# Winograd convolution stage: tap matmuls and the hand-over of the middle products, worked in two row halves

A Trainium2 kernel in raw Bass, reviewed for correctness before it was run.

## The reference

~~~python
import numpy as np
import jax
import jax.numpy as jnp
def _softmax(x, axis=-1):
    return jax.nn.softmax(x, axis=axis)
def _gelu(x):
    return jax.nn.gelu(x, approximate=True)
def _silu(x):
    return jax.nn.silu(x)
def _sigmoid(x):
    return jax.nn.sigmoid(x)
def _layernorm(x, axis=-1, eps=1e-5):
    m = jnp.mean(x, axis=axis, keepdims=True)
    v = jnp.var(x, axis=axis, keepdims=True)
    return (x - m) / jnp.sqrt(v + eps)
def _scatter_add(tgt, idx, src, axis=0):
    return tgt.at[idx].add(src)
def _segment_sum(src, seg, n):
    return jax.ops.segment_sum(src, seg, n)
kernel_name = 'mk_conv_preact_d2_conv_nchw128_1a9ae1'
def setup_inputs(seed: int = 0):
    np.random.seed(seed)
    _w = jnp.asarray
    def _rec_inputs():
        import jax
        import jax.numpy as jnp
        _gk = jax.random.key(seed)
        x = 7.22e-05 + 1 * jax.random.normal(jax.random.fold_in(_gk, 1), (16, 128, 64, 64), jnp.float32)
        return x
    x = _rec_inputs()
    def _L0_conv_setup():
        import jax, jax.numpy as jnp
        import numpy as np
        INPUT_BITS = 8
        OUT_PREC_BITS = 8
        OUT_RANGE_BITS = 4
        VMAX = 0.6
        CUR_SCALE = 0.01
        CUBIC = 0.1
        KH, KW = (3, 3)
        SH, SW = (1, 1)
        PAD = 1
        WP = 4
        B, CIN, COUT, F, T = (16, 128, 128, 64, 64)
        def dac(x):
            levels = 2.0 ** (INPUT_BITS - 1) - 1.0
            return jnp.round(jnp.clip(x, -1.0, 1.0) * levels) / levels * VMAX
        def adc(y):
            step = 2.0 ** (-OUT_PREC_BITS)
            qmax = 2.0 ** OUT_RANGE_BITS
            return jnp.clip(jnp.round(y * CUR_SCALE / step) * step, -qmax, qmax)
        def unfold2d(v, kh, kw, sh, sw):
            _, _, Tin, Fin = v.shape
            Tp = (Tin - kh) // sh + 1
            Fp = (Fin - kw) // sw + 1
            rows = []
            for i in range(kh):
                cols = []
                for j in range(kw):
                    cols.append(v[:, :, i:i + (Tp - 1) * sh + 1:sh, j:j + (Fp - 1) * sw + 1:sw])
                rows.append(jnp.stack(cols, axis=-1))
            return jnp.stack(rows, axis=-2)
        key = jax.random.key(seed)
        k1, k2, k3, k4 = jax.random.split(key, 4)
        return {'x': jax.random.normal(k1, (B, CIN, F, T), dtype=jnp.float32), 'g_pos': jax.random.uniform(k2, (WP - 1, COUT, CIN, KH, KW), dtype=jnp.float32), 'g_neg': jax.random.uniform(k3, (WP - 1, COUT, CIN, KH, KW), dtype=jnp.float32), 'bias': jax.random.normal(k4, (COUT,), dtype=jnp.float32), 'input_factor': jnp.float32(1.0), 'output_factor': jnp.float32(0.05)}
    _L0_conv_all = _L0_conv_setup()
    _L0_conv_in = {k: v for k, v in _L0_conv_all.items() if k in ('g_pos', 'g_neg', 'bias', 'input_factor', 'output_factor', )}
    del _L0_conv_all
    def _L1_conv_setup():
        import jax, jax.numpy as jnp
        import numpy as np
        BS, C, H, W = (4, 128, 64, 64)
        IC = C // 2
        key = jax.random.key(seed)
        k0, k1, k2, k3, k4, k5 = jax.random.split(key, 6)
        s_in = 1.0 / np.sqrt(C)
        s_ic = 1.0 / np.sqrt(IC)
        return {'x': jax.random.normal(k0, (BS, C, H, W), dtype=jnp.float32), 'Wq': jax.random.normal(k1, (IC, C), dtype=jnp.float32) * s_in, 'Wk': jax.random.normal(k2, (IC, C), dtype=jnp.float32) * s_in, 'Wv': jax.random.normal(k3, (IC, C), dtype=jnp.float32) * s_in, 'B': jax.random.normal(k4, (IC, IC), dtype=jnp.float32) * 0.02, 'Wm': jax.random.normal(k5, (C, IC), dtype=jnp.float32) * s_ic}
    _L1_conv_all = _L1_conv_setup()
    _L1_conv_in = {k: v for k, v in _L1_conv_all.items() if k in ('Wq', 'Wk', 'Wv', 'B', 'Wm', )}
    del _L1_conv_all
    return {
        "x": x,
        "L0_conv_g_pos": _L0_conv_in["g_pos"],
        "L0_conv_g_neg": _L0_conv_in["g_neg"],
        "L0_conv_bias": _L0_conv_in["bias"],
        "L0_conv_input_factor": _L0_conv_in["input_factor"],
        "L0_conv_output_factor": _L0_conv_in["output_factor"],
        "L1_conv_Wq": _L1_conv_in["Wq"],
        "L1_conv_Wk": _L1_conv_in["Wk"],
        "L1_conv_Wv": _L1_conv_in["Wv"],
        "L1_conv_B": _L1_conv_in["B"],
        "L1_conv_Wm": _L1_conv_in["Wm"],
    }
def reference(x, L0_conv_g_pos, L0_conv_g_neg, L0_conv_bias, L0_conv_input_factor, L0_conv_output_factor, L1_conv_Wq, L1_conv_Wk, L1_conv_Wv, L1_conv_B, L1_conv_Wm):
    import jax
    import jax.numpy as jnp
    def _L0_conv_ref(x, g_pos, g_neg, bias, input_factor, output_factor):
        import jax, jax.numpy as jnp
        import numpy as np
        INPUT_BITS = 8
        OUT_PREC_BITS = 8
        OUT_RANGE_BITS = 4
        VMAX = 0.6
        CUR_SCALE = 0.01
        CUBIC = 0.1
        KH, KW = (3, 3)
        SH, SW = (1, 1)
        PAD = 1
        WP = 4
        B, CIN, COUT, F, T = (16, 128, 128, 64, 64)
        def dac(x):
            levels = 2.0 ** (INPUT_BITS - 1) - 1.0
            return jnp.round(jnp.clip(x, -1.0, 1.0) * levels) / levels * VMAX
        def adc(y):
            step = 2.0 ** (-OUT_PREC_BITS)
            qmax = 2.0 ** OUT_RANGE_BITS
            return jnp.clip(jnp.round(y * CUR_SCALE / step) * step, -qmax, qmax)
        def unfold2d(v, kh, kw, sh, sw):
            _, _, Tin, Fin = v.shape
            Tp = (Tin - kh) // sh + 1
            Fp = (Fin - kw) // sw + 1
            rows = []
            for i in range(kh):
                cols = []
                for j in range(kw):
                    cols.append(v[:, :, i:i + (Tp - 1) * sh + 1:sh, j:j + (Fp - 1) * sw + 1:sw])
                rows.append(jnp.stack(cols, axis=-1))
            return jnp.stack(rows, axis=-2)
        v = dac(x * input_factor)
        v = jnp.swapaxes(v, -2, -1)
        v = jnp.pad(v, ((0, 0), (0, 0), (PAD, PAD), (PAD, PAD)))
        patches = unfold2d(v, KH, KW, SH, SW)
        fv = patches + CUBIC * patches ** 3
        g = g_pos - g_neg
        outs = [jnp.einsum('bctfyx,ocyx->btfo', fv, g[i]) for i in range(WP - 1)]
        mem_out = adc(outs[-1])
        for i, bit in enumerate(reversed(range(WP - 1))):
            mem_out = mem_out + adc(outs[i]) * 2.0 ** bit
        mem_out = mem_out * output_factor
        result = mem_out + bias
        return jnp.transpose(result, (0, 3, 2, 1))
    def _L1_conv_ref(x, Wq, Wk, Wv, B, Wm):
        import jax, jax.numpy as jnp
        import numpy as np
        BS, C, H, W = (4, 128, 64, 64)
        IC = C // 2
        bs, c, h, w = x.shape
        xf = x.reshape(bs, c, h * w)
        q = jnp.einsum('jc,bct->bjt', Wq, xf)
        k = jnp.einsum('jc,bct->bjt', Wk, xf)
        v = jnp.einsum('jc,bct->bjt', Wv, xf)
        ek = jnp.exp(k)
        eB = jnp.exp(B)
        num = jnp.einsum('ji,bit->bjt', eB, ek * v)
        den = jnp.einsum('ji,bit->bjt', eB, ek)
        out = q * (num / den)
        out = jnp.einsum('oj,bjt->bot', Wm, out)
        return out.reshape(bs, c, h, w)
    def _gn(v, G=32, eps=1e-5):
        B_, C_, H_, W_ = v.shape
        g = v.reshape(B_, G, C_ // G, H_, W_)
        m = jnp.mean(g, axis=(2, 3, 4), keepdims=True)
        s = jnp.var(g, axis=(2, 3, 4), keepdims=True)
        return ((g - m) / jnp.sqrt(s + eps)).reshape(v.shape)
    def _ln_c(v, eps=1e-6):
        m = jnp.mean(v, axis=1, keepdims=True)
        s = jnp.var(v, axis=1, keepdims=True)
        return (v - m) / jnp.sqrt(s + eps)
    def _ln_t(v, eps=1e-5):
        m = jnp.mean(v, axis=-1, keepdims=True)
        s = jnp.var(v, axis=-1, keepdims=True)
        return (v - m) / jnp.sqrt(s + eps)
    def _to_tokens(v):
        B_, C_, H_, W_ = v.shape
        return v.reshape(B_, C_, H_ * W_).transpose(0, 2, 1)
    def _from_tokens(t, like):
        B_, C_, H_, W_ = like.shape
        return t.transpose(0, 2, 1).reshape(B_, C_, H_, W_)
    x = x + _L0_conv_ref(_gn(x), L0_conv_g_pos, L0_conv_g_neg, L0_conv_bias, L0_conv_input_factor, L0_conv_output_factor)
    x = x + _L1_conv_ref(_gn(x), L1_conv_Wq, L1_conv_Wk, L1_conv_Wv, L1_conv_B, L1_conv_Wm)
    return x
_drawn_inputs = setup_inputs
def setup_inputs(seed=0):
    import zlib
    import numpy as np
    out = dict(_drawn_inputs(seed))
    spreads = {}
    factors = {'L0_conv_g_pos': 7.296, 'L0_conv_g_neg': 7.311, 'L1_conv_B': 8.0}
    for name, (base, spread) in spreads.items():
        noise = np.random.default_rng([zlib.crc32(name.encode()), seed]).standard_normal(out[name].shape)
        drawn = base * np.exp(spread * noise) if base else spread * noise
        out[name] = jnp.asarray(drawn.astype(out[name].dtype))
    for name, factor in factors.items():
        out[name] = (out[name] * factor).astype(out[name].dtype)
    return out
~~~

## The kernel before

This version passed the check below.

Parts that the change does not touch are left out, as marked.

~~~python
from contextlib import ExitStack
import concourse.bass as bass
from concourse import mybir
ALU = mybir.AluOpType
ACT = mybir.ActivationFunctionType
F32 = mybir.dt.float32
F16 = mybir.dt.float16
I16 = mybir.dt.int16
P = 128
B, H, W = 16, 64, 64
NP = 3
IC = 64
GROUP = 4
EPS = 1e-5
ROWS = 16
NG = H // ROWS
PX = ROWS * W
HALF = PX // 2
TP = ROWS // 2
STEPS = NG * NP
LAYER2 = 4
LAST_ORDER = (("keys_values", 0), ("keys_values", 1), ("sums", 0), ("keys_values", 2), ("sums", 1),
              ("keys_values", 3), ("queries", 0), ("sums", 2), ("queries", 1), ("sums", 3), ("queries", 2),
              ("mix", 0), ("queries", 3), ("mix", 1), ("mix", 2), ("mix", 3))
UNSPLIT = 2
LEVELS = 127.0
C = 0.6 / LEVELS
ALPHA = 0.1 * C * C
KAPPA = 1023.0 / (LEVELS + ALPHA * LEVELS ** 3)
WSCALE = 64.0
STEP = 2.0 ** -8
ADC = C * 0.01 / STEP / (KAPPA * WSCALE)
CLIP = 16.0 / STEP
ROUND = 1.5 * 2.0 ** 23
ROOT = (KAPPA * ALPHA) ** 0.5
def conv_layers_kernel(nc, x, g_pos, g_neg, bias, in_factor, out_factor, Wq, Wk, Wv, Bm, Wm, out):
    x_v = x.rearrange("b c h w -> c b (h w)")
    out_v = out.rearrange("b c h w -> c b (h w)")
    gp_v = g_pos.rearrange("i o c y x -> o i (c y x)")
    gn_v = g_neg.rearrange("i o c y x -> o i (c y x)")
    ctx = ExitStack()
    with ctx:
        def sb(name, shape, dt=F32):
            return ctx.enter_context(nc.sbuf_tensor(name, shape, dt))
        def sem(name):
            return ctx.enter_context(nc.semaphore(name))
        xs = [sb(f"xs{i}", [P, H * W]) for i in range(2)]
        x1 = sb("x1", [P, 2, H * W])
        fh = sb("fh", [P, H + 2, W], F16)
        fl = sb("fl", [P, H + 2, W], F16)
        T = [sb(f"T{i}", [P, 2, 4, H // 2, W], F16) for i in range(2)]
        TH = [t[:, 0] for t in T]
        TL = [t[:, 1] for t in T]
        WH = sb("WH", [P, NP, 3, 4, P], F16)
        WL = sb("WL", [P, NP, 3, 4, P], F16)
        lv = [sb(f"lv{i}", [P, PX]) for i in range(2)]
        q16 = [sb(f"q16{i}", [P, PX], I16) for i in range(2)]
        nn = sb("nn", [P, PX], F16)
        m2 = sb("m2", [P, HALF])
        uall = sb("uall", [P, NP, PX], I16)
        u = [uall[:, i, :] for i in range(NP)]
        nn2 = u[0].bitcast(F16)
        zf = sb("zf", [P, HALF])
# ... lines 64 to 82 left out
        sbb = work("sb", F16, HALF)
        wm32 = m2[:, 0:P]
        def two(name, shape):
            return [sb(f"{name}{i}", shape) for i in range(2)]
# ... lines 87 to 109 left out
        CK = P * 9
# ... lines 111 to 115 left out
        pairs = [ctx.enter_context(nc.psum_tensor(f"pair{i}", [P, 2, HALF], F32)) for i in range(3)]
        L = [ctx.enter_context(nc.psum_tensor(f"L{i}", [P, HALF], F32)) for i in range(2)]
        banks = [[t[:, :] for t in L]] + [[t[:, 0, :], t[:, 1, :]] for t in pairs]
        loaded = [sem(f"loaded{g}") for g in range(NG)]
        stored = [sem(f"stored{g}") for g in range(NG)]
# ... lines 121 to 136 left out
        small_done = sem("small_done")
        mid_ready = sem("mid_ready")
        m2_copied = sem("m2_copied")
        mid_mixed = sem("mid_mixed")
        conv_ready = sem("conv_ready")
# ... lines 142 to 191 left out
        def turn_bank(n):
            return L[n - 6][:, :] if n in (6, 7) else pairs[min(n, 5) // 2][:, min(n, 5) % 2, :]
        def winograd_rows(eng, f, t, g, which=range(4)):
            d = [f[:, g * ROWS + k:g * ROWS + k + ROWS - 1:2, :] for k in range(4)]
            rows = slice(g * TP, (g + 1) * TP)
            for k in which:
                a, b, op = ((0, 2, ALU.subtract), (1, 2, ALU.add), (2, 1, ALU.subtract), (3, 1, ALU.subtract))[k]
                last = eng.tensor_tensor(t[:, k, rows, :], d[a], d[b], op)
            return last
        block = ctx.enter_context(nc.Block())
        def integers(image, q):
# ... lines 203 to 205 left out
        def phases(eng, phase):
            phase(0, 0, (False, False, True, True))
            phase(1, 1, (False, True, True, True))
            with eng.Fori(2, B - 3, 2) as p:
                phase(p, 0, (True, True, True, True))
                phase(p + 1, 1, (True, True, True, True))
            phase(B - 2, 0, (True, True, True, True))
            phase(B - 1, 1, (True, True, True, False))
            phase(B, 0, (True, True, False, False))
        @block.sync
        def _(sp):
            def load(image, parity, g):
                cols = slice(g * PX, (g + 1) * PX)
                sp.dma_start(xs[parity][:, cols].rearrange("p (a n) -> p a n", a=1),
                             x_v[:, bass.ds(image, 1), cols]).then_inc(loaded[g], 16)
            def store(image, parity, k):
                sp.wait_ge(second_done, nth(image, NG, k))
                cols = slice(k * PX, (k + 1) * PX)
                sp.dma_start(out_v[:, bass.ds(image, 1), cols],
                             x1[:, parity, cols].rearrange("p (a n) -> p a n", a=1)
                             ).then_inc(stored[k], 16)
            load(0, 0, 0)
# ... lines 228 to 248 left out
                if nxt:
                    if prev:
                        sp.wait_ge(first_done, nth(p - 1, NG, NG - 1))
                    else:
                        sp.wait_ge(stats_in[0], NG)
                    load(p + 1, 1 - parity, NG - 1)
                for g in range(NG):
                    if nxt and g < NG - 1 and not (isinstance(p, int) and p + 2 >= B):
                        sp.wait_ge(first_done, nth(p, NG, g))
                        load(p + 2, parity, g)
                    if prev:
                        store(p - 1, 1 - parity, g)
            phases(sp, phase)
            for k in range(NG):
                sp.wait_ge(stored[k], 16 * B)
        @block.tensor
        def _(pe):
            def turn_plane(i):
                if i:
                    pe.wait_ge(w_diff, i)
                else:
                    pe.wait_ge(w_diff0, 1)
                if i == NP - 1:
                    pe.wait_ge(gvar[0], 1)
                d = gp[:, i * CK:(i + 1) * CK].rearrange("p (c y x) -> p y x c", y=3, x=3)
                one, half, minus = ident[:, :], halves[:, 0, :], halves[:, 1, :]
                for y in range(3):
                    n = i * 3 + y
                    if n == 8:
                        pe.wait_ge(w_done, 6)
                    for j, terms in enumerate((((0, one),), ((0, half), (2, half), (1, half)),
                                               ((0, half), (2, half), (1, minus)), ((2, one),))):
                        for k, (x, eye) in enumerate(terms):
                            last = nc.tensor.matmul(turn_bank(n)[:, j * P:(j + 1) * P], d[:, y, x], eye,
                                                    start=k == 0, stop=k == len(terms) - 1)
                    last.then_inc(w_turned, 1)
            def turn_small():
                pe.wait_ge(small_loaded, 16 * 7)
                pe.wait_ge(w_done, 9)
                nc.tensor.transpose(L[0][:, 0:P], wqk_in, ident[:, :])
                nc.tensor.transpose(L[0][:, P:P + IC], wv_in[0:IC, :], ident[0:IC, 0:IC])
                nc.tensor.transpose(L[1][:, 0:P], bm_in, ident[:, :])
                nc.tensor.transpose(L[1][:, P:2 * P], wm_in, ident[:, :]).then_inc(small_turned, 1)
            def taps(out, plane, parity, g, j, fresh):
                rows = slice(g * TP, (g + 1) * TP)
                out = out.rearrange("p (t w) -> p t w", w=W)
                for y, lo, hi in ((1, 0, W), (0, 1, W), (2, 0, W - 1)):
                    wh, wl = WH[:, plane, y, j, :], WL[:, plane, y, j, :]
                    th, tl = (t[parity][:, j, rows, y - 1 + lo:y - 1 + hi] for t in (TH, TL))
                    to = out[:, :, lo:hi]
                    nc.tensor.matmul(to, wh, th, start=fresh and y == 1, stop=False, skip_group_check=True)
                    nc.tensor.matmul(to, wh, tl, start=False, stop=False, skip_group_check=True)
                    last = nc.tensor.matmul(to, wl, th, start=False, stop=y == 2, skip_group_check=True)
                return last
            def middle(p, parity, n, j, first_image):
                g, i = divmod(n, NP)
                if j == 1:
                    if i == 0 and first_image and g == 0:
                        pe.wait_ge(first_rows, 1)
                    elif i == 0:
                        pe.wait_ge(th_ready, nth(p, NG, g))
                        pe.wait_ge(tl_ready, nth(p, NG, g))
                    if first_image and g == 0:
                        pe.wait_ge(w_done, 3 * (i + 1))
                    else:
                        pe.wait_ge(rounded, nth(p, STEPS, n - 3))
                last = taps(pairs[n % 3][:, j - 1, :], i, parity, g, j, True)
                if j == 2:
                    last.then_inc(mid_ready, 1)
            def outer(p, parity, n, j):
                g, i = divmod(n, NP)
                if j == 0:
                    if isinstance(p, int) and p == 0 and n == 0:
                        pe.wait_ge(th_ready, 1)
                        pe.wait_ge(tl_ready, 1)
                    pe.wait_ge(mid_mixed, nth(p, STEPS, n))
                last = taps(pairs[n % 3][:, j // 3, :], i, parity, g, j, False)
                if j == 3:
                    last.then_inc(conv_ready, 1)
            def group_stats(which, image):
                pe.wait_ge(spread[which], nth(image, 1, 0))
                nc.tensor.matmul(L[which][:, 0:GROUP + 1], gsum[:, :], gin[which][:, :],
                                 start=True, stop=True).then_inc(grouped[which], 1)
            def project(bank, cols, w, parts=range(3)):
                high, low = (t[:, cols * IC:(cols + 1) * IC] for t in wqkv)
                for m in parts:
                    lhsT, rhs = ((high, zh[w]), (low, zh[w]), (high, zl[w]))[m]
                    for h in range(2):
                        last = nc.tensor.matmul(bank[h * IC:(h + 1) * IC, :], lhsT,
                                                rhs[:, h * HALF:(h + 1) * HALF], start=m == 0,
                                                stop=m == 2, skip_group_check=True)
                return last
            def keys_values(image, k, w, nxt):
                pe.wait_ge(zh_ready, nth(image, NG, k))
                if k and not w:
                    pe.wait_ge(second_done, nth(image, NG, k - 1))
                if isinstance(image, int) and image == 0 and k == 0:
                    pe.wait_ge(small_done, 1)
                if k == 0 and nxt:
                    pe.wait_ge(gvar[0], nth(image, 1, 0, -2))
                if w:
                    pe.wait_ge(rounded, STEPS * B)
                project(banks[w][0], 1, w, (0, 1))
                project(banks[w][1], 2, w, (0, 1))
                if isinstance(image, int) and image == B - 1 and k % 2 == 0:
                    pe.wait_ge(last_zl, k // 2 + 1)
                elif isinstance(image, int) and image == B - 1:
                    pe.wait_ge(zl_ready, nth(image, 2 * NG, k))
                else:
                    pe.wait_ge(zl_ready, nth(image, 2 * NG, 2 * k + 1))
                project(banks[w][0], 1, w, (2,))
                project(banks[w][1], 2, w, (2,)).then_inc(kv_ready, 1)
            def numerator_denominator(image, k, w):
                pe.wait_ge(exp_ready, nth(image, NG, k))
                nc.tensor.matmul(banks[w][0], eb2[:, :], ek[w], start=True, stop=True)
                pe.wait_ge(ekv_ready, nth(image, NG, k))
                nc.tensor.matmul(banks[w][1], eb2[:, :], ekv[w], start=True, stop=True).then_inc(nd_ready, 1)
            def queries(image, k, w):
                pe.wait_ge(rec_ready, nth(image, NG, k))
                project(banks[w][0], 0, w).then_inc(q_ready, 1)
            def mix(image, k, w):
                pe.wait_ge(o_low, nth(image, NG, k - UNSPLIT if w else k))
                for h, src in ((0, sa[w]), (1, sbb[w])):
                    out = banks[w][1 - h]
                    nc.tensor.matmul(out, wmh[:, :], src, start=True, stop=False)
                    last = nc.tensor.matmul(out, wml[h][:, :], src, start=False, stop=True)
                last.then_inc(mix_ready, 1)
            def mix_unsplit(image, k, w):
                if k == 0:
                    pe.wait_ge(wm_ready, 2)
                pe.wait_ge(o_ready, nth(image, NG, k))
                for h in range(2):
                    half = slice(h * IC, (h + 1) * IC)
                    last = nc.tensor.matmul(banks[w][1 - h], wm32[half, :], rec[w][half, :], start=True, stop=True)
                last.then_inc(mix_ready, 1)
            def phase(p, parity, images):
                prev2, prev, cur, nxt = images
                first_image = isinstance(p, int) and p == 0
                for n in range(STEPS):
                    k, late = divmod(n - LAYER2, 2)
                    second = prev and cur and n >= LAYER2
                    if n == 0:
                        have, o = prev, (p - 1, 1 - parity, STEPS - 1)
                    else:
                        have, o = cur, (p, parity, n - 1)
# ... lines 394 to 417 left out
                if not cur:
                    for stage, k in LAST_ORDER:
                        if stage == "keys_values":
                            keys_values(p - 1, k, k, False)
                        elif stage == "sums":
                            numerator_denominator(p - 1, k, k)
                        elif stage == "queries":
                            queries(p - 1, k, k)
                        elif k < UNSPLIT:
                            mix_unsplit(p - 1, k, k)
                        else:
                            mix(p - 1, k, k)
            pe.wait_ge(consts_made, 1)
            group_stats(0, 0)
            turn_plane(0)
            turn_plane(1)
            phases(pe, phase)
        @block.scalar
        def _(act):
            def high_weights(i):
                for y in range(3):
                    n = 3 * i + y
                    act.wait_ge(w_turned, n + 1)
                    nc.scalar.activation(WH[:, i, y, :, :].rearrange("p j o -> p (j o)"), turn_bank(n),
                                         ACT.Identity, scale=WSCALE).then_inc(w_high, 1)
            def small_weights():
                act.wait_ge(small_turned, 1)
                nc.scalar.activation(wqkv[0][:, :], L[0][:, 0:3 * IC], ACT.Identity, scale=WSCALE)
                nc.scalar.activation(wmh[:, :], L[1][:, P:2 * P], ACT.Identity, scale=WSCALE).then_inc(small_high, 1)
                act.wait_ge(zeroed, 2)
                for h in range(2):
                    d = slice(h * IC, (h + 1) * IC)
                    nc.scalar.activation(eb2[d, d], L[1][d, d], ACT.Exp).then_inc(b_exp, 1)
            def level(image, parity, q):
                if q == 0:
                    act.wait_ge(scale_ready, nth(image, 1, 0))
                b = q % 2
                if not (isinstance(image, int) and image == 0 and q < 2):
                    act.wait_ge(quantised, nth(image, NG, q - 2))
                nc.scalar.activation(q16[b][:, :], xs[parity][:, q * PX:(q + 1) * PX], ACT.Identity,
                                     bias=bi1[:, :], scale=sc1[:, :]).then_inc(leveled, 1)
            def cubic(image, q):
                b = q % 2
                act.wait_ge(quantised, nth(image, NG, q))
                if not (isinstance(image, int) and image == 0 and q < 2):
                    act.wait_ge(fl_ready, nth(image, NG, q - 2))
                    act.wait_ge(fh_ready, nth(image, NG, q - 2))
                nc.scalar.activation(lv[b][:, :], integers(image, q), ACT.Square, scale=ROOT
                                     ).then_inc(squared, 1)
            def copy_m2(p, n, first_image):
                act.wait_ge(mid_ready, nth(p, STEPS, n))
                if not first_image or n >= 1:
                    act.wait_ge(mid_mixed, nth(p, STEPS, n - 1))
                nc.scalar.copy(m2[:, :], pairs[n % 3][:, 1, :]).then_inc(m2_copied, 1)
            def adc_round(p, n, first_image):
                i = n % NP
                act.wait_ge(conv_ready, nth(p, STEPS, n))
                if not first_image or n >= NP:
                    act.wait_ge(first_done, nth(p, NG, n // NP - 1))
                nc.scalar.activation(u[i].rearrange("p (t e w) -> p e t w", e=2, w=W),
                                     pairs[n % 3][:, :, :].rearrange("p e (t w) -> p e t w", w=W),
                                     ACT.Identity, scale=ADC).then_inc(rounded, 1)
            def add_bias(p, parity, g):
                xg = xs[parity][:, g * PX:(g + 1) * PX]
                nc.scalar.activation(xg, xg, ACT.Identity, bias=bcol[:, :]).then_inc(biased, 1)
            def z_high(image, parity, k, w):
                if k == 0:
                    act.wait_ge(z_scale, nth(image, 1, 0))
                if not w:
                    act.wait_ge(q_ready, nth(image, NG, k - 1))
                nc.scalar.activation(zh[w], x1[:, parity, k * PX:(k + 1) * PX], ACT.Identity,
                                     bias=bi2[:, :], scale=rs[1][:, :]).then_inc(zh_ready, 1)
            def exponent(image, k, w):
                act.wait_ge(kv_ready, nth(image, NG, k))
                nc.scalar.activation(ek[w], banks[w][0], ACT.Exp, scale=1.0 / WSCALE).then_inc(exp_ready, 1)
            def gated_high(image, k, w):
                act.wait_ge(o_ready, nth(image, NG, k))
                nc.scalar.copy(sa[w][0:IC, :], rec[w][0:IC, :])
                nc.scalar.copy(sbb[w][IC:P, :], rec[w][IC:P, :]).then_inc(o_high, 1)
            def phase(p, parity, images):
                prev2, prev, cur, nxt = images
                first_image = isinstance(p, int) and p == 0
                for n in range(STEPS):
                    k, late = divmod(n - LAYER2, 2)
                    second = prev and cur and n >= LAYER2
                    if cur:
                        copy_m2(p, n, first_image)
                    if first_image and n == 0:
                        high_weights(NP - 1)
                        level(0, 0, 3)
                        cubic(0, 3)
                    if first_image and n == 1:
                        small_weights()
                    if prev and cur and n in (3, 5, 7, 9):
                        z_high(p - 1, 1 - parity, (n - 3) // 2, 0)
                    if second:
                        gated_high(p - 1, k, 0) if late else exponent(p - 1, k, 0)
# ... lines 515 to 522 left out
                    if n == 0 and prev:
                        adc_round(p - 1, STEPS - 1, False)
                    elif n > 0 and n != 7 and cur:
                        adc_round(p, n - 1, first_image)
                    if nxt and n in (5, 11):
                        cubic(p + 1, (n - 5) // 2)
                if not cur and prev:
# ... lines 530 to 533 left out
                    for k in range(UNSPLIT, NG):
                        gated_high(p - 1, k, k)
            act.wait_ge(factors_loaded, 16 * 3)
            nc.scalar.activation(inf[:, :], inf[:, :], ACT.Identity, scale=LEVELS).then_inc(factor_scaled, 1)
            act.wait_ge(consts_made, 1)
            level(0, 0, 0)
            level(0, 0, 1)
# ... lines 541 to 545 left out
            cubic(0, 2)
            phases(act, phase)
        @block.vector
        def _(dve):
# ... lines 550 to 557 left out
            def small_low():
# ... lines 559 to 564 left out
                for h in range(2):
                    rows = slice(h * IC, (h + 1) * IC)
                    last = nc.vector.scalar_tensor_tensor(out=wml[h][rows, :], in0=L[1][rows, P:2 * P], scalar=WSCALE,
                                                          in1=wmh[rows, :], op0=ALU.mult, op1=ALU.subtract)
                last.then_inc(small_done, 1)
            def channel_stats(which, src, image, g):
                st = st12[which]
                for h in range(2):
                    c = 2 * g + h
                    last = nc.vector.bn_stats(st[:, c, :], src[:, c * HALF:(c + 1) * HALF])
                last.then_inc(stats_in[which], 1)
                if g == NG - 1:
                    waits_apart(dve, (stats_in[which], nth(image, NG, NG - 1)))
                    nc.vector.bn_aggr(mv[which][:, :], st[:, :, :].rearrange("p a b -> p (a b)")
                                      ).then_inc(aggregated[which], 1)
            def group_moments(which, image):
                dve.wait_ge(grouped[which], nth(image, 1, 0))
                nc.vector.bn_stats(gst[which][:, :], L[which][:, 0:GROUP]).then_inc(gstats[which], 1)
                waits_apart(dve, (gstats[which], nth(image, 1, 0)))
                nc.vector.bn_aggr(gmv[which][:, :], gst[which][:, :]).then_inc(gmean[which], 1)
                dve.wait_ge(gmean[which], nth(image, 1, 0))
                nc.vector.tensor_scalar(gv[which][:, :], L[which][:, GROUP:GROUP + 1], 1.0 / GROUP, gmv[which][:, 1:2],
                                        ALU.mult, ALU.add).then_inc(gvar[which], 1)
            def stats_x(image, parity, g):
                dve.wait_ge(loaded[g], nth(image, 16, 15))
                channel_stats(0, xs[parity], image, g)
            def quantise(image, q):
                b = q % 2
                dve.wait_ge(leveled, nth(image, NG, q))
                nc.vector.tensor_scalar(integers(image, q), q16[b][:, :], LEVELS, -LEVELS, ALU.min, ALU.max
                                        ).then_inc(quantised, 1)
            def split_f(image, q):
                b = q % 2
                dve.wait_ge(squared, nth(image, NG, q))
                nc.vector.scalar_tensor_tensor(out=lv[b][:, :], in0=lv[b][:, :], scalar=KAPPA,
                                               in1=integers(image, q), op0=ALU.add, op1=ALU.mult
                                               ).then_inc(f_ready, 1)
                dve.wait_ge(f_ready, nth(image, NG, q))
                if q == 0 and not (isinstance(image, int) and image == 0):
                    dve.wait_ge(th_ready, nth(image, NG, NG - 1, 1))
                    dve.wait_ge(fl_ready, nth(image, NG, NG - 1, 1))
                rows = slice(1 + q * ROWS, 1 + (q + 1) * ROWS)
                nc.vector.tensor_scalar(fh[:, rows, :], lv[b][:, :].rearrange("p (r w) -> p r w", w=W),
                                        ROUND, ROUND, ALU.add, ALU.subtract).then_inc(fh_ready, 1)
            def rows_high(image, parity, g):
                dve.wait_ge(fh_ready, nth(image, NG, min(g + 1, NG - 1)))
                if not (isinstance(image, int) and image < 2):
                    dve.wait_ge(conv_ready, nth(image, STEPS, STEPS - 1, 2))
                winograd_rows(nc.vector, fh, TH[parity], g).then_inc(th_ready, 1)
            def rows_low(image, parity, g):
                dve.wait_ge(fl_ready, nth(image, NG, min(g + 1, NG - 1)))
                if not (isinstance(image, int) and image < 2):
                    dve.wait_ge(conv_ready, nth(image, STEPS, STEPS - 1, 2))
                winograd_rows(nc.vector, fl, TL[parity], g).then_inc(tl_ready, 1)
            def mix_middle(p, n):
                pair, m = pairs[n % 3], m2
                dve.wait_ge(m2_copied, nth(p, STEPS, n))
                nc.vector.tensor_tensor(pair[:, 1, :], pair[:, 0, :], m[:, :], ALU.subtract)
                nc.vector.tensor_tensor(pair[:, 0, :], pair[:, 0, :], m[:, :], ALU.add).then_inc(mid_mixed, 1)
            def combine_planes(p, g):
                dve.wait_ge(rounded, nth(p, STEPS, NP * g + 1))
                nc.vector.tensor_scalar(uall[:, 0:2, :], uall[:, 0:2, :], CLIP, -CLIP, ALU.min, ALU.max
                                        ).then_inc(clipped, 1)
                dve.wait_ge(clipped, nth(p, NG, g))
                nc.vector.scalar_tensor_tensor(out=u[1], in0=u[0], scalar=2.0, in1=u[1],
                                               op0=ALU.mult, op1=ALU.add).then_inc(summed, 1)
            def first_residual(p, parity, g):
                cols = slice(g * PX, (g + 1) * PX)
                dve.wait_ge(rounded, nth(p, STEPS, NP * g + 2))
                nc.vector.tensor_scalar(u[2], u[2], CLIP, -CLIP, ALU.min, ALU.max).then_inc(clipped_last, 1)
                dve.wait_ge(summed, nth(p, NG, g))
                dve.wait_ge(clipped_last, nth(p, NG, g))
                nc.vector.tensor_tensor(u[1], u[1], u[2], ALU.add).then_inc(combined, 1)
                dve.wait_ge(combined, nth(p, NG, g))
                dve.wait_ge(biased, nth(p, NG, g))
                if g == 0 and not (isinstance(p, int) and p < 2):
                    for k in range(NG):
                        dve.wait_ge(stored[k], nth(p, 16, 15, 2))
                nc.vector.scalar_tensor_tensor(out=x1[:, parity, cols], in0=u[1], scalar=fin[:, :],
                                               in1=xs[parity][:, cols], op0=ALU.mult, op1=ALU.add
                                               ).then_inc(first_done, 1)
            def stats_x1(p, parity, g):
                dve.wait_ge(first_done, nth(p, NG, g))
                channel_stats(1, x1[:, parity, :], p, g)
            def weighted_values(image, k, w):
                dve.wait_ge(exp_ready, nth(image, NG, k))
                nc.vector.scalar_tensor_tensor(out=ekv[w], in0=banks[w][1], scalar=1.0 / WSCALE, in1=ek[w],
                                               op0=ALU.mult, op1=ALU.mult).then_inc(ekv_ready, 1)
            def ratio(image, k, w):
                dve.wait_ge(nd_ready, nth(image, NG, k))
                nc.vector.reciprocal(rec[w], banks[w][0]).then_inc(rec_ready, 1)
                dve.wait_ge(rec_ready, nth(image, NG, k))
                nc.vector.tensor_tensor(rec[w], banks[w][1], rec[w], ALU.mult).then_inc(ratio_ready, 1)
            def gate(image, k, w):
                dve.wait_ge(q_ready, nth(image, NG, k))
                dve.wait_ge(ratio_ready, nth(image, NG, k))
                nc.vector.scalar_tensor_tensor(out=rec[w], in0=banks[w][0], scalar=1.0 / WSCALE, in1=rec[w],
                                               op0=ALU.mult, op1=ALU.mult).then_inc(o_ready, 1)
            def gated_low(image, k, w):
                dve.wait_ge(o_high, nth(image, NG, k - UNSPLIT if w else k))
# ... lines 665 to 667 left out
            def second_residual(image, parity, k, w):
                dve.wait_ge(mix_ready, nth(image, NG, k))
                for h in range(2):
                    xh = x1[:, parity, (2 * k + h) * HALF:(2 * k + h + 1) * HALF]
                    last = nc.vector.scalar_tensor_tensor(out=xh, in0=banks[w][1 - h], scalar=1.0 / WSCALE,
                                                          in1=xh, op0=ALU.mult, op1=ALU.add)
                last.then_inc(second_done, 1)
            def last_z_low(image, parity, k):
                dve.wait_ge(z_scale, nth(image, 1, 0))
# ... lines 677 to 681 left out
            def phase(p, parity, images):
                prev2, prev, cur, nxt = images
                p_is_first = isinstance(p, int) and p == 0
                for n in range(STEPS):
                    k, late = divmod(n - LAYER2, 2)
                    second = prev and cur and n >= LAYER2
                    m, image, mpar = (n - 2, p, parity) if n >= 2 else (n - 2 + STEPS, p - 1, 1 - parity)
                    have = cur if n >= 2 else prev
                    whole = have and m % NP == NP - 1
# ... lines 691 to 696 left out
                    if second:
                        gate(p - 1, k, 0) if late else weighted_values(p - 1, k, 0)
                    if nxt and n == STEPS - 1:
                        rows_low(p + 1, 1 - parity, 0)
                    if second and late:
                        gated_low(p - 1, k, 0)
                    if n == STEPS - 1 and cur:
                        stats_x1(p, parity, 2)
                    if have and m % NP == NP - 2 and n != 9:
# ... lines 706 to 737 left out
                    if cur and n in (2, 3):
                        rows_high(p, parity, n)
                    if nxt and n == STEPS - 2:
                        rows_high(p + 1, 1 - parity, 0)
                    if nxt and n in (6, 9, 11):
# ... lines 743 to 769 left out
            for t in (fh, fl):
                for r in (0, H + 1):
                    last = nc.vector.memset(t[:, r, :], 0.0)
                last.then_inc(pads_zero, 1)
            dve.wait_ge(const_step, 2)
            nc.vector.tensor_reduce(mask[:, :], ident[:, :].rearrange("p (b j) -> p j b", j=GROUP),
# ... lines 776 to 798 left out
        def _(pool):
# ... lines 800 to 849 left out
            def z_low(image, parity, k, w):
                for h in range(2):
# ... lines 852 to 860 left out
                    pool.wait_ge(zh_ready, nth(image, NG, k))
                    cols = slice(h * HALF, (h + 1) * HALF)
                    nc.gpsimd.tensor_tensor(zl[w][:, cols], zf[:, :], zh[w][:, cols], ALU.subtract
                                            ).then_inc(zl_ready, 1)
            def low_part(image, q):
                pool.wait_ge(fh_ready, nth(image, NG, q))
                rows = slice(1 + q * ROWS, 1 + (q + 1) * ROWS)
                if q == 0 and not (isinstance(image, int) and image == 0):
                    pool.wait_ge(tl_ready, nth(image, NG, NG - 1, 1))
                nc.gpsimd.tensor_tensor(fl[:, rows, :], lv[q % 2][:, :].rearrange("p (r w) -> p r w", w=W),
                                        fh[:, rows, :], ALU.subtract).then_inc(fl_ready, 1)
            def phase(p, parity, images):
                prev2, prev, cur, nxt = images
                second = prev and cur
                if not cur:
                    pool.wait_ge(mid_mixed, STEPS * B)
                    nc.gpsimd.tensor_tensor(wm32, wmh[:, :], wml[0][:, :], ALU.add).then_inc(wm_ready, 1)
                    pool.wait_ge(wm_ready, 1)
# ... lines 879 to 913 left out
_INS = ["x", "L0_conv_g_pos", "L0_conv_g_neg", "L0_conv_bias", "L0_conv_input_factor", "L0_conv_output_factor",
        "L1_conv_Wq", "L1_conv_Wk", "L1_conv_Wv", "L1_conv_B", "L1_conv_Wm"]
_OUT = ((B, P, H, W), "float32")
def kernel(**inputs):
# ... lines 918 to 920 left out
    from concourse.bass_utils import run_bass_kernel_spmd as _run
    nc = _bacc.Bacc("TRN2", target_bir_lowering=False, num_devices=1)
    arrays, args = {}, []
    for name in _INS:
        a = _np.atleast_1d(_np.ascontiguousarray(inputs[name]))
        arrays[f"in_{name}_dram"] = a
        args.append(nc.dram_tensor(f"in_{name}_dram", a.shape, _mybir.dt.from_np(a.dtype), kind="ExternalInput").ap())
    shape, dtype = _OUT
    args.append(nc.dram_tensor("out_0_dram", shape, _mybir.dt.from_np(_np.dtype(dtype)), kind="ExternalOutput").ap())
# ... lines 930 to 933 left out
~~~

## The change

Each Winograd tap group is issued as two halves of `PART` = 4 rows instead of one pass over 8 rows. The scalar engine can then start copying the second middle product into `m2` once its first half is finished, while the tensor engine works on the other half. `mid_ready` and `m2_copied` now count two per step, and `mix_middle` waits for the second copy. The aim is to shorten the chain from middle taps to copy, mix and outer taps.

~~~diff
--- before.py
+++ after.py
@@ -16,8 +16,9 @@
 NG = H // ROWS
 PX = ROWS * W
 HALF = PX // 2
 TP = ROWS // 2
+PART = TP // 2
 STEPS = NG * NP
 LAYER2 = 4
 LAST_ORDER = (("keys_values", 0), ("keys_values", 1), ("sums", 0), ("keys_values", 2), ("sums", 1),
               ("keys_values", 3), ("queries", 0), ("sums", 2), ("queries", 1), ("sums", 3), ("queries", 2),
@@ -288,11 +289,12 @@
                 nc.tensor.transpose(L[0][:, 0:P], wqk_in, ident[:, :])
                 nc.tensor.transpose(L[0][:, P:P + IC], wv_in[0:IC, :], ident[0:IC, 0:IC])
                 nc.tensor.transpose(L[1][:, 0:P], bm_in, ident[:, :])
                 nc.tensor.transpose(L[1][:, P:2 * P], wm_in, ident[:, :]).then_inc(small_turned, 1)
-            def taps(out, plane, parity, g, j, fresh):
-                rows = slice(g * TP, (g + 1) * TP)
-                out = out.rearrange("p (t w) -> p t w", w=W)
+            def taps(out, plane, parity, g, j, fresh, part):
+                here = slice(part * PART, (part + 1) * PART)
+                rows = slice(g * TP + part * PART, g * TP + (part + 1) * PART)
+                out = out.rearrange("p (t w) -> p t w", w=W)[:, here, :]
                 for y, lo, hi in ((1, 0, W), (0, 1, W), (2, 0, W - 1)):
                     wh, wl = WH[:, plane, y, j, :], WL[:, plane, y, j, :]
                     th, tl = (t[parity][:, j, rows, y - 1 + lo:y - 1 + hi] for t in (TH, TL))
                     to = out[:, :, lo:hi]
@@ -311,19 +313,21 @@
                     if first_image and g == 0:
                         pe.wait_ge(w_done, 3 * (i + 1))
                     else:
                         pe.wait_ge(rounded, nth(p, STEPS, n - 3))
-                last = taps(pairs[n % 3][:, j - 1, :], i, parity, g, j, True)
-                if j == 2:
-                    last.then_inc(mid_ready, 1)
+                for part in range(2):
+                    last = taps(pairs[n % 3][:, j - 1, :], i, parity, g, j, True, part)
+                    if j == 2:
+                        last.then_inc(mid_ready, 1)
             def outer(p, parity, n, j):
                 g, i = divmod(n, NP)
                 if j == 0:
                     if isinstance(p, int) and p == 0 and n == 0:
                         pe.wait_ge(th_ready, 1)
                         pe.wait_ge(tl_ready, 1)
                     pe.wait_ge(mid_mixed, nth(p, STEPS, n))
-                last = taps(pairs[n % 3][:, j // 3, :], i, parity, g, j, False)
+                for part in range(2):
+                    last = taps(pairs[n % 3][:, j // 3, :], i, parity, g, j, False, part)
                 if j == 3:
                     last.then_inc(conv_ready, 1)
             def group_stats(which, image):
                 pe.wait_ge(spread[which], nth(image, 1, 0))
@@ -464,12 +468,14 @@
                     act.wait_ge(fh_ready, nth(image, NG, q - 2))
                 nc.scalar.activation(lv[b][:, :], integers(image, q), ACT.Square, scale=ROOT
                                      ).then_inc(squared, 1)
             def copy_m2(p, n, first_image):
-                act.wait_ge(mid_ready, nth(p, STEPS, n))
                 if not first_image or n >= 1:
                     act.wait_ge(mid_mixed, nth(p, STEPS, n - 1))
-                nc.scalar.copy(m2[:, :], pairs[n % 3][:, 1, :]).then_inc(m2_copied, 1)
+                for part in range(2):
+                    cols = slice(part * PART * W, (part + 1) * PART * W)
+                    act.wait_ge(mid_ready, nth(p, 2 * STEPS, 2 * n + part))
+                    nc.scalar.copy(m2[:, cols], pairs[n % 3][:, 1, cols]).then_inc(m2_copied, 1)
             def adc_round(p, n, first_image):
                 i = n % NP
                 act.wait_ge(conv_ready, nth(p, STEPS, n))
                 if not first_image or n >= NP:
@@ -617,9 +623,9 @@
                     dve.wait_ge(conv_ready, nth(image, STEPS, STEPS - 1, 2))
                 winograd_rows(nc.vector, fl, TL[parity], g).then_inc(tl_ready, 1)
             def mix_middle(p, n):
                 pair, m = pairs[n % 3], m2
-                dve.wait_ge(m2_copied, nth(p, STEPS, n))
+                dve.wait_ge(m2_copied, nth(p, 2 * STEPS, 2 * n + 1))
                 nc.vector.tensor_tensor(pair[:, 1, :], pair[:, 0, :], m[:, :], ALU.subtract)
                 nc.vector.tensor_tensor(pair[:, 0, :], pair[:, 0, :], m[:, :], ALU.add).then_inc(mid_mixed, 1)
             def combine_planes(p, g):
                 dve.wait_ge(rounded, nth(p, STEPS, NP * g + 1))
~~~

## The check

The check is the build for the chip, then a run in the instruction-level simulator with its race detector on. The run must end, and the outputs must be finite and agree with the reference within bounds. The ways it can end:

A. it passes
B. a data race: two accesses to the same memory (SBUF, PSUM or DRAM) that nothing orders, a PSUM bank conflict among them
C. a semaphore race: a wait that different increments can meet, or an increment or clear that is not ordered with a wait and can change what the wait sees
D. deadlock or hang: instructions wait on each other for ever, whether the build finds the cycle, the simulator stops, or the run times out
E. NaN or inf turns up in an output or on the way
F. wrong values: finite, but they differ from the reference by more than the check allows
G. a read of memory that was never written or still holds another tile's data, or an access out of bounds
H. the build refuses the kernel: no space, an operand or instruction that the hardware rules do not allow, or a check of the builder such as low-precision accumulation
I. the chip stops the program with an error

## The review, before the run

**Geometry.** `HALF` is 512 fp32, so each `pairs[n % 3][:, e, :]` is exactly one 2 KiB PSUM bank. `PART * W` is 256, so part 0 is columns 0–255 and part 1 is columns 256–511 of the same bank. The split is inside a bank, not across banks.

**PE against ACT on `pairs[n % 3][:, 1, :]` (least trusted).**
- In `middle` with `j == 2`, part 0 issues nine matmuls and the last raises `mid_ready`. PE goes straight on to nine part-1 matmuls into columns 256–511.
- In `copy_m2`, ACT waits for `nth(p, 2 * STEPS, 2 * n + part)`. For part 0 that is 24p + 2n + 1, which the part-0 increment alone meets.
- ACT then runs `nc.scalar.copy(m2[:, cols], pairs[n % 3][:, 1, cols])`. Nothing orders this read against PE's part-1 writes; the overlap is the purpose of the change.
- The bytes differ, but bank and all four quadrants are the same. The Trainium skill's page "PSUM — Partial Sum Buffer" says a TensorE write and a ScalarE read of one bank × quadrant collide even at disjoint columns, and must be guarded by bank.
- The window is wide. Nine 256-column matmuls take about 9 × 107 ns warm, near 1 µs. The copy becomes eligible at the start of that window.
- The part-1 matmul with `start=True` also changes the written-bits of the whole bank, including the columns ACT is reading.
- Before the change, `mid_ready` came only after the bank's last middle write, so the bank was quiet.

**Written-bits across the halves.**
- `start=fresh and y == 1` is now true once per part, so each middle bank gets two starts. Part 1's start clears the bits of columns 0–255 and sets only 256–511. The data stays.
- DVE's `mix_middle` rewrites both banks but sets no bits.
- `outer` then runs with `fresh=False`. Its first part-0 matmul (`y == 1`, full width) finds clear bits and overwrites the mixed M1 ± M2. Later taps add onto that.
- Part 1 accumulates correctly. Part 0, which is 4 of every 8 tile rows in both `e` banks, keeps only the outer term.
- `skip_group_check=True` silences the group check. This fault alone would give finite wrong values in half the convolution rows, with no error until the output comparison.

**Semaphore counts.**
- `mid_ready` rises twice per step in PE order. ACT waits for 24p + 2n + 1, then 24p + 2n + 2. Safe.
- `m2_copied` rises twice per step. `mix_middle` waits for `2 * n + 1`, meaning 24p + 2n + 2, so both halves of `m2` are present. Safe.
- The totals are 24 × 16 = 384. Each semaphore has a single incrementing engine, so no wait is ambiguous.

**`m2` reuse.** ACT still waits for `mid_mixed` of step n − 1 before it overwrites either half. Safe. The end-of-kernel `wm32` alias follows `pool.wait_ge(mid_mixed, STEPS * B)`. Safe.

**Deadlock.** ACT's wait for `mid_mixed(n-1)` now comes before `mid_ready(n)`. The former depends on copies ACT has already issued, so no cycle appears.

**Bank reuse over n.** The `rounded` wait for n − 3 still precedes the first write. `conv_ready` is raised after outer `j == 3`, part 1. Safe.

**Shapes.** `rows` runs from `g*TP + part*PART` for 4 rows and `here` selects the same 4 of 8. The edge columns `y - 1 + lo : y - 1 + hi` are unchanged. No index leaves its tensor.

**Uninitialised reads.** Part 0 and part 1 together cover all 512 columns before DVE reads them. No NaN source appears.

Two independent faults stand. The unordered access to one PSUM bank occurs while the program runs, at the first middle hand-over. The lost partial sum shows only when the outputs are compared. A race detector that works by bank stops first; one that looked only at bytes would leave the wrong values.

Chances: A 2%, B 60%, C 2%, D 1%, E 1%, F 31%, G 1%, H 1%, I 1%.

Forecast: B

## The result

The version failed with a data race.

~~~text
PsumBankConflict: PSUM bank conflict (core 0): Activation READ(pair0) and the earlier PE WRITE(pair0) both use PSUM bank 1, partitions 0-31, and nothing orders them: the earlier instruction is PE instruction #85 and engine Activation is only synchronized with PE instructions through #76. Two engines may not access one 2048-byte PSUM bank within the same 32-partition quadrant at the same time, reads included and whether or not their bytes overlap (here partitions 0-127 on PE and 0-127 on Activation): the bank is one single-ported RAM per partition and the hardware does not arbitrate. On trn2 the NEFF runs to completion and NRT reports TRAINIUM_NC_ERROR_TYPE_PSUM_COLLISION (NRT_EXEC_COMPLETED_WITH_ERR, code 1004), a colliding read can return corrupted data and a colliding Activation or DVE write is mostly dropped; measured for every pairing of a PE write, an Activation read or write and a DVE read or write in one block, clean across quadrants and across banks. Order the two with a semaphore wait, or put them on different banks. (neuron-cc's scheduler fences such pairs, in a pass concourse does not run; Tile serializes the accesses to each PSUM bank.)
Prior Instruction I-366 :  PE Matmult out=[dt.float32@pair0_set+768:[[1024, 128], [64, 4], [1, 63]]] in=[dt.float16@T0_set+4353:[[16384, 128], [64, 4], [1, 63]], dt.float16@WL_set+1280:[[4608, 128], [1, 128]]] start_tensor_calc=False stop_tensor_calc=True tile_size=(128, 128) tile_position=(0, 0)  update:S[mid_ready]++1
Current Instruction I-6665 : ACT TensorCopy wait:S[mid_ready]>=1 out=[dt.float32@m2_set:[[512, 128], [1, 256]]] in=[dt.float32@pair0_set+512:[[1024, 128], [1, 256]]]  update:S[m2_copied]++1
~~~

## The repair

A later version passed the same check. Against the failing version:

~~~diff
--- before.py
+++ after.py
@@ -292,38 +292,38 @@
                 nc.tensor.transpose(L[1][:, P:2 * P], wm_in, ident[:, :]).then_inc(small_turned, 1)
             def taps(out, plane, parity, g, j, fresh, part):
                 here = slice(part * PART, (part + 1) * PART)
                 rows = slice(g * TP + part * PART, g * TP + (part + 1) * PART)
                 out = out.rearrange("p (t w) -> p t w", w=W)[:, here, :]
                 for y, lo, hi in ((1, 0, W), (0, 1, W), (2, 0, W - 1)):
                     wh, wl = WH[:, plane, y, j, :], WL[:, plane, y, j, :]
                     th, tl = (t[parity][:, j, rows, y - 1 + lo:y - 1 + hi] for t in (TH, TL))
                     to = out[:, :, lo:hi]
-                    nc.tensor.matmul(to, wh, th, start=fresh and y == 1, stop=False, skip_group_check=True)
+                    nc.tensor.matmul(to, wh, th, start=fresh and y == 1 and part == 0, stop=False, skip_group_check=True)
                     nc.tensor.matmul(to, wh, tl, start=False, stop=False, skip_group_check=True)
                     last = nc.tensor.matmul(to, wl, th, start=False, stop=y == 2, skip_group_check=True)
                 return last
             def middle(p, parity, n, j, first_image):
                 g, i = divmod(n, NP)
                 if j == 1:
                     if i == 0 and first_image and g == 0:
                         pe.wait_ge(first_rows, 1)
                     elif i == 0:
                         pe.wait_ge(th_ready, nth(p, NG, g))
                         pe.wait_ge(tl_ready, nth(p, NG, g))
                     if first_image and g == 0:
                         pe.wait_ge(w_done, 3 * (i + 1))
                     else:
                         pe.wait_ge(rounded, nth(p, STEPS, n - 3))
                 for part in range(2):
                     last = taps(pairs[n % 3][:, j - 1, :], i, parity, g, j, True, part)
-                    if j == 2:
-                        last.then_inc(mid_ready, 1)
+                if j == 2:
+                    last.then_inc(mid_ready, 1)
             def outer(p, parity, n, j):
                 g, i = divmod(n, NP)
                 if j == 0:
                     if isinstance(p, int) and p == 0 and n == 0:
                         pe.wait_ge(th_ready, 1)
                         pe.wait_ge(tl_ready, 1)
                     pe.wait_ge(mid_mixed, nth(p, STEPS, n))
                 for part in range(2):
                     last = taps(pairs[n % 3][:, j // 3, :], i, parity, g, j, False, part)
@@ -463,24 +463,22 @@
             def cubic(image, q):
                 b = q % 2
                 act.wait_ge(quantised, nth(image, NG, q))
                 if not (isinstance(image, int) and image == 0 and q < 2):
                     act.wait_ge(fl_ready, nth(image, NG, q - 2))
                     act.wait_ge(fh_ready, nth(image, NG, q - 2))
                 nc.scalar.activation(lv[b][:, :], integers(image, q), ACT.Square, scale=ROOT
                                      ).then_inc(squared, 1)
             def copy_m2(p, n, first_image):
+                act.wait_ge(mid_ready, nth(p, STEPS, n))
                 if not first_image or n >= 1:
                     act.wait_ge(mid_mixed, nth(p, STEPS, n - 1))
-                for part in range(2):
-                    cols = slice(part * PART * W, (part + 1) * PART * W)
-                    act.wait_ge(mid_ready, nth(p, 2 * STEPS, 2 * n + part))
-                    nc.scalar.copy(m2[:, cols], pairs[n % 3][:, 1, cols]).then_inc(m2_copied, 1)
+                nc.scalar.copy(m2[:, :], pairs[n % 3][:, 1, :]).then_inc(m2_copied, 1)
             def adc_round(p, n, first_image):
                 i = n % NP
                 act.wait_ge(conv_ready, nth(p, STEPS, n))
                 if not first_image or n >= NP:
                     act.wait_ge(first_done, nth(p, NG, n // NP - 1))
                 nc.scalar.activation(u[i].rearrange("p (t e w) -> p e t w", e=2, w=W),
                                      pairs[n % 3][:, :, :].rearrange("p e (t w) -> p e t w", w=W),
                                      ACT.Identity, scale=ADC).then_inc(rounded, 1)
             def add_bias(p, parity, g):
@@ -618,19 +616,19 @@
                     dve.wait_ge(conv_ready, nth(image, STEPS, STEPS - 1, 2))
                 winograd_rows(nc.vector, fh, TH[parity], g).then_inc(th_ready, 1)
             def rows_low(image, parity, g):
                 dve.wait_ge(fl_ready, nth(image, NG, min(g + 1, NG - 1)))
                 if not (isinstance(image, int) and image < 2):
                     dve.wait_ge(conv_ready, nth(image, STEPS, STEPS - 1, 2))
                 winograd_rows(nc.vector, fl, TL[parity], g).then_inc(tl_ready, 1)
             def mix_middle(p, n):
                 pair, m = pairs[n % 3], m2
-                dve.wait_ge(m2_copied, nth(p, 2 * STEPS, 2 * n + 1))
+                dve.wait_ge(m2_copied, nth(p, STEPS, n))
                 nc.vector.tensor_tensor(pair[:, 1, :], pair[:, 0, :], m[:, :], ALU.subtract)
                 nc.vector.tensor_tensor(pair[:, 0, :], pair[:, 0, :], m[:, :], ALU.add).then_inc(mid_mixed, 1)
             def combine_planes(p, g):
                 dve.wait_ge(rounded, nth(p, STEPS, NP * g + 1))
                 nc.vector.tensor_scalar(uall[:, 0:2, :], uall[:, 0:2, :], CLIP, -CLIP, ALU.min, ALU.max
                                         ).then_inc(clipped, 1)
                 dve.wait_ge(clipped, nth(p, NG, g))
                 nc.vector.scalar_tensor_tensor(out=u[1], in0=u[0], scalar=2.0, in1=u[1],
                                                op0=ALU.mult, op1=ALU.add).then_inc(summed, 1)
~~~

## Which parts matter

Each of these was run through the same check:

- only the part of the repair at lines 319 to 320 (from `if j == 2:`) of the failing version: deadlocked ("DeadlockException: Deadlock detected! / simulate(): machine quiescent with 51 timeline(s) still parked — deadlock: /   core 0 I-514: parked on DeviceAcquire { device: Engine { engine: PE, component: WAIT_STAGE }, role: OTHER, parts: DeviceParts { mask: 65535, mode: 0 } }")
- the repair without its part at lines 301 to 301 (from `nc.tensor.matmul(to, wh, th, start=fresh and y == 1, stop=False, skip_`) of the failing version: gave wrong values ("output 0 (16, 128, 64, 64): relative error 5.660e-02 (under 2e-2 is asked for); farthest at (6, 14, 34, 23): -2.5367519855499268 for -1.7395730018615723")
- the repair without its part at lines 472 to 477 (from `if not first_image or n >= 1:`) of the failing version: read memory that it had not written, or went out of bounds ("RuntimeError: Attempt to read data for sbuf tensor m2 (id: 20) accessed memory that's partially uninitialized")
- the repair without its part at lines 627 to 627 (from `dve.wait_ge(m2_copied, nth(p, 2 * STEPS, 2 * n + 1))`) of the failing version: deadlocked ("DeadlockException: Deadlock detected! / simulate(): machine quiescent with 54 timeline(s) still parked — deadlock: /   core 0 I-434: parked on DeviceAcquire { device: Engine { engine: PE, component: WAIT_STAGE }, role: OTHER, parts: DeviceParts { mask: 65535, mode: 0 } }")
- only the part of the repair at lines 301 to 301 (from `nc.tensor.matmul(to, wh, th, start=fresh and y == 1, stop=False, skip_`) of the failing version: failed with a data race, as before
- only the part of the repair at lines 472 to 477 (from `if not first_image or n >= 1:`) of the failing version: failed with a data race, as before

## Why

**The two accesses.** The message names the bank `pairs[0][:, 1, :]`, called PSUM bank 1, and both instructions can be placed in the code.
- The earlier one writes `pair0_set+768`, in four rows of 63. That is column 256 of the second bank, so part 1 with `hi = W - 1`, the `y == 2` tap.
- Its weights start at `WL_set+1280`, which is 2 × 512 + 2 × 128: plane 0, `y == 2`, `j == 2`.
- Its input starts at `T0_set+4353`, which is 2 × 2048 + 4 × 64 + 1: `j == 2`, row 4, shifted by one.
- It is therefore the last matmul of `middle` for image 0, step 0, part 1.
- The later one is ACT's copy of the first 256 columns of that bank, waiting for `mid_ready>=1`: part 0 of `copy_m2` in the same step.

**The fault.** In code order, PE issues nine matmuls for part 0 (three `y`, three products). The last of them runs `last.then_inc(mid_ready, 1)`, and nine matmuls for part 1 follow. ACT's wait is met by the first increment. That is why ACT is "only synchronized with PE instructions through #76" while the write is #85: the gap is exactly the nine matmuls of part 1. The bytes are disjoint, but both accesses use partitions 0-127 of one 2048-byte bank. Before the change, the only increment came after the bank's last middle write.

**What removes the race.** Moving `if j == 2:` out of the part loop makes the single increment follow part 1. Two other parts bring the counts back to one per step, and the runs show that they must go together.
- With only the `mid_ready` move, the run deadlocked. ACT's second copy of step n then needs 2n + 2 increments. At the latest this stops at step 1: `copy_m2(0, 1)` needs the fourth, from `middle` of step 3. That waits for `rounded`, raised by `adc_round(0, 0)`, which comes after `copy_m2(0, 1)` in ACT's visible order. The tool does not show at which step it stopped.
- With the repair but the old `copy_m2`, DVE's wait for one `m2_copied` was met by the first half copy, and `m2` was read partly unwritten.
- With the repair but the old `mix_middle` wait, DVE wanted two `m2_copied` in step 0. ACT gives one there, and its next copy waits for `mid_mixed`, which DVE raises only afterwards. That run deadlocked.
- With only the new `copy_m2`, the race stayed: its wait for 1 is still met by part 0.

The repair is a real ordering and does not merely silence the check. It gives up the overlap of the copy with the matmuls into the same bank.

**A second fault.** The change at `start=fresh and y == 1 and part == 0` has nothing to do with the race: alone, it failed with the race as before. It is needed all the same, because the repair without it gave relative error 5.660e-02. Part 1's start clears the written-bits of the whole bank, so the outer taps overwrite part 0's mixed sum. The worst element is in row 34: group 2, row 2 of 16, tile row 1, which is part 0.

**Not settled.** No run leaves out only the `mid_ready` move; by the counts the race would remain (not run). Whether the overlap could be kept with the halves in different banks was not run. The tool text does not name the written-bits; that cause rests on the code and the place of the worst element.

## On a chip

Yes. The tool message and the Trainium skill's page "PSUM — Partial Sum Buffer" both say that a PE write and a ScalarE read of one bank and quadrant that happen at the same time collide even at disjoint bytes: the run ends with code 1004, and the read can return corrupted data. The same page's rule that a start clears the bits of the whole bank, on the quadrants it writes (here all four), means that the second fault would also give wrong sums on a chip, with no error.

## The review in hindsight

The review forecast B and was right. The deciding step was to convert `PART * W` into columns 256–511 of one 2 KiB bank, and then to note that ACT's wait for 24p + 2n + 1 is met by the part-0 increment alone. It applied the rule by bank and quadrant, not by byte overlap, and named the exact pair that the tool later reported, at the first middle hand-over.

It also found the second fault, `start=fresh and y == 1` true once per part. It said that this would give finite wrong values by itself, and the run of the repair without that line bears it out. It ordered the two faults correctly by when each can be seen: the race during execution, the lost sums only at the comparison. The semaphore totals that it marked safe do match in number. There is no real flaw to name.

## What to carry to other kernels

When a hand-over through PSUM is split into parts, check first whether the parts lie in different banks or quadrants. A semaphore for the first part does not make it safe to read while the matmul engine writes the second part in the same bank and quadrant.
A split can also double a `start=True`: check that no later start in the same bank and quadrant clears the bits of sums onto which matmuls still have to add.
If the number of increments per step changes, check every wait on that semaphore with it. Partial changes of the counts here ended in deadlocks, in a read of unwritten memory and in the same race.
